# A change to a kernel

A Trainium2 kernel in Tile for eight cores. Each change is traced through the code before it is run; then its result is given, and at the end why.

## The inputs

From the reference program:

~~~python
kernel_name = 'mk_prb_d1_jaxref_r4_5e4d83'
~~~

The reference program's inputs, by name, type and shape, before any split over the cores:

~~~text
L0_attn_x: bfloat16 [2, 1024, 512]
L0_attn_Wq: bfloat16 [512, 512]
L0_attn_Wk: bfloat16 [512, 512]
L0_attn_Wv: bfloat16 [512, 512]
L0_attn_Wg: bfloat16 [512, 512]
L0_attn_Wo: bfloat16 [512, 512]
L0_attn_gamma: bfloat16 [512]
L0_attn_beta: bfloat16 [512]
L0_ffn_up_kernel: bfloat16 [512, 2048]
L0_ffn_up_bias: bfloat16 [2048]
L0_ffn_down_kernel: bfloat16 [2048, 512]
L0_ffn_down_bias: bfloat16 [512]
~~~

## The kernel

This version passes the check below.

~~~python
import concourse.bass as bass
import concourse.tile as tile
from concourse import mybir
BF = mybir.dt.bfloat16
F32 = mybir.dt.float32
I16 = mybir.dt.int16
A = mybir.AluOpType
ACT = mybir.ActivationFunctionType
X = mybir.AxisListType.X
D = 512
EPS = 1e-5
_CORES8 = ("core_a", "core_b", "hbm")
def input_shard_spec():
    head = (("core_b", "hbm"), None)
    return {
        "L0_attn_Wq": head,
        "L0_attn_Wk": head,
        "L0_attn_Wv": head,
        "L0_attn_Wg": head,
        "L0_ffn_up_kernel": (None, _CORES8),
        "L0_ffn_down_kernel": (_CORES8, None),
    }
def kernel(tc: tile.TileContext, ins: dict, outs: list) -> None:
    nc = tc.nc
    x = ins["L0_attn_x"]
    out = outs[0]
    V, S, P, T = nc.vector, nc.scalar, nc.gpsimd, nc.tensor
    with (
        tc.sbuf_pool(name="sb", bufs=1) as sb,
        tc.psum_pool(name="pm", bufs=2) as pm,
        tc.psum_pool(name="pt", bufs=2) as pt,
    ):
        def mk(shape, dt, name):
            return sb.tile(shape, dt, name=name)
        wup = mk([128, 8, 1024], BF, "wup")
        wdn = mk([128, 2, 8, 512], BF, "wdn")
        yr = mk([128, 8, 128], BF, "yr")
        gath = mk([128, 8, 2, 512], BF, "gath")
        with tc.collective(
            replica_groups=[list(range(8))],
            shared_outs=[wup[:], wdn[:], yr[:], gath[:]],
            sems=8,
        ) as cc:
            pid = nc.sync.partition_id()
            bidx = nc.sync.snap(pid // 4)
            up_n = mk([128, 4, 256], BF, "up_n")
            dn_n = mk([128, 2, 512], BF, "dn_n")
            nc.scalar.dma_start(out=up_n[:], in_=ins["L0_ffn_up_kernel"].rearrange("(k p) f -> p k f", p=128))
            wn = {}
            for nm in ("g", "v", "k", "q"):
                wn[nm] = mk([128, 512], BF, "wn_" + nm)
            def load_w(eng, nm):
                eng.dma_start(out=wn[nm][:], in_=ins["L0_attn_W" + nm][:, :])
            xb = mk([128, 8, 512], BF, "xb")
            def load_x(n0, n1):
                nc.sync.dma_start(
                    out=xb[:, n0:n1, :],
                    in_=x[bass.ds(bidx, 1), 128 * n0:128 * n1, :].rearrange("o (n p) d -> p (o n) d", p=128),
                )
            load_w(nc.scalar, "g")
            load_w(nc.scalar, "v")
            nc.scalar.preload_act_table_set("natural_log_exp_and_others")
            load_x(0, 2)
            load_x(2, 4)
            load_w(nc.sync, "k")
            load_w(nc.sync, "q")
            load_x(4, 8)
            nc.sync.dma_start(out=dn_n[:], in_=ins["L0_ffn_down_kernel"].rearrange("(k p) f -> p k f", p=128))
            xo = mk([128, 2, 512], BF, "xo")
            nc.sync.dma_start(
                out=xo[:], in_=x[:, bass.ds(pid * 128, 128), :].rearrange("b p d -> p b d"))
            ubr = mk([8, 256], BF, "ubr")
            gbr = mk([8, 128], BF, "gbr")
            cb = mk([3, 512], BF, "cb")
            nc.sync.dma_start(out=ubr[:], in_=ins["L0_ffn_up_bias"].rearrange("(r f) -> r f", r=8))
            nc.sync.dma_start(out=gbr[0:4, :], in_=ins["L0_attn_gamma"].rearrange("(r f) -> r f", r=4))
            nc.sync.dma_start(out=gbr[4:8, :], in_=ins["L0_attn_beta"].rearrange("(r f) -> r f", r=4))
            nc.sync.dma_start(out=cb[2:3, :], in_=ins["L0_ffn_down_bias"].rearrange("(r f) -> r f", r=1))
            wo_n = mk([128, 4, 512], BF, "wo_n")
            nc.sync.dma_start(out=wo_n[:], in_=ins["L0_attn_Wo"].rearrange("(k p) f -> p k f", p=128))
            ident = mk([128, 128], BF, "ident")
            P.memset(ident[:], 0.0)
            P.affine_select(out=ident[:], in_=ident[:], compare_op=A.not_equal, fill=1.0, base=0,
                            pattern=[[-1, 128]], channel_multiplier=1)
            L = mk([128, 4, 32], BF, "Lmat")
            Lc = mk([128, 4, 32], BF, "Lc")
            P.memset(L[:], 1.0)
            P.affine_select(out=L[:], in_=L[:], compare_op=A.is_ge, fill=0.0, base=0,
                            pattern=[[32, 4], [1, 32]], channel_multiplier=-1)
            P.affine_select(out=L[:], in_=L[:], compare_op=A.is_ge, fill=0.0, base=-16,
                            pattern=[[-32, 4], [0, 32]], channel_multiplier=1)
            P.affine_select(out=L[:], in_=L[:], compare_op=A.is_ge, fill=0.0, base=31,
                            pattern=[[32, 4], [0, 32]], channel_multiplier=-1)
            P.memset(Lc[:], -1.0)
            P.affine_select(out=Lc[:], in_=Lc[:], compare_op=A.is_gt, fill=0.0, base=0,
                            pattern=[[-32, 4], [-1, 32]], channel_multiplier=1)
            P.affine_select(out=Lc[:], in_=Lc[:], compare_op=A.is_ge, fill=0.0, base=15,
                            pattern=[[32, 4], [0, 32]], channel_multiplier=-1)
            P.affine_select(out=Lc[:], in_=Lc[:], compare_op=A.is_ge, fill=0.0, base=0,
                            pattern=[[-32, 4], [0, 32]], channel_multiplier=1)
            P.tensor_tensor(out=L[:], in0=L[:], in1=Lc[:], op=A.add)
            H = mk([128, 8], BF, "Hmat")
            P.memset(H[:], 1.0)
            P.affine_select(out=H[:], in_=H[:], compare_op=A.is_ge, fill=0.0, base=0,
                            pattern=[[-16, 8]], channel_multiplier=1)
            P.affine_select(out=H[:], in_=H[:], compare_op=A.is_ge, fill=0.0, base=15,
                            pattern=[[16, 8]], channel_multiplier=-1)
            cm = mk([128, 4, 32], I16, "cmask")
            P.memset(cm[:], 1)
            cmask = mk([128, 8, 32], I16, "cmask8")
            for g in range(4):
                P.affine_select(out=cm[32 * g:32 * g + 32, 0, :], in_=cm[32 * g:32 * g + 32, 0, :],
                                compare_op=A.is_ge, fill=0, base=0, pattern=[[1, 32]], channel_multiplier=-1)
            V.tensor_copy(cmask[:], cm[:, 0:1, :].to_broadcast([128, 8, 32]))
            onesm = mk([128, 128], BF, "onesm")
            P.memset(onesm[:], 1.0)
            Asb = mk([128, 4, 8, 32], BF, "Asb")
            V.memset(Asb[:], 0.0)
            nhalf = mk([128, 2], F32, "nhalf")
            P.memset(nhalf[:], -0.5)
            sel = mk([3, 128], BF, "sel")
            P.memset(sel[:], 1.0)
            P.memset(sel[0:1, :], 0.0)
            nmu = mk([3, 256], BF, "nmu")
            P.memset(nmu[:], 0.0)
            dfull = [mk([128, 32, 17], F32, f"dfull{i}") for i in range(2)]
            M = [mk([128, 32, 17], F32, f"M{i}") for i in range(2)]
            Ts = [mk([128, 32, 17], BF, f"T{i}") for i in range(2)]
            for i in range(2):
                V.memset(dfull[i][:, :, 16:17], 0.0)
                V.memset(M[i][:, :, 16:17], 0.0)
            def quant(pq, wt, G, tag):
                am = mk([128, G, 4], F32, tag + "am")
                g = G // len(pq)
                for k, part in enumerate(pq):
                    V.tensor_reduce(out=am[:, g * k:g * k + g], in_=part, axis=X, op=A.max, apply_absolute_value=True)
                    yield
                ab = mk([128, G, 4], BF, tag + "ab")
                V.tensor_scalar(out=ab[:], in0=am[:], scalar1=1e-30, scalar2=None, op0=A.max)
                yield
                sc4 = mk([128, G, 4], BF, tag + "sc4")
                V.tensor_scalar(out=sc4[:].bitcast(I16), in0=ab[:].bitcast(I16), scalar1=0x7F80, scalar2=None,
                                op0=A.bitwise_and)
                yield
                inv = mk([128, G, 4], BF, tag + "inv")
                V.tensor_scalar(out=inv[:].bitcast(I16), in0=sc4[:].bitcast(I16), scalar1=-1, scalar2=0x7F00 + 0x100,
                                op0=A.mult, op1=A.add)
                yield
                def over_rows(t):
                    return t[:].unsqueeze(2).to_broadcast([128, G, 32, 4])
                xs = mk([128, G, 32, 4], BF, tag + "xs")
                V.tensor_tensor(out=xs[:], in0=wt, in1=over_rows(inv), op=A.mult)
                yield
                pe = mk([128, G, 32, 4], BF, tag + "pe")
                V.tensor_scalar(out=pe[:].bitcast(I16), in0=xs[:].bitcast(I16), scalar1=0x7F80, scalar2=None,
                                op0=A.bitwise_and)
                yield
                V.tensor_scalar(out=xs[:].bitcast(I16), in0=xs[:].bitcast(I16), scalar1=1, scalar2=None,
                                op0=A.bitwise_or)
                yield
                V.tensor_scalar(out=pe[:], in0=pe[:], scalar1=1.0, scalar2=96.0, op0=A.max, op1=A.mult)
                yield
                V.tensor_tensor(out=xs[:], in0=xs[:], in1=pe[:], op=A.add)
                yield
                V.tensor_tensor(out=xs[:], in0=xs[:], in1=pe[:], op=A.subtract)
                yield
                V.tensor_scalar(out=xs[:], in0=xs[:], scalar1=6.0, scalar2=-6.0, op0=A.min, op1=A.max)
                yield
                sc = mk([128, G, 4], BF, tag + "sc")
                V.tensor_scalar(out=sc[:], in0=sc4[:], scalar1=0.25, scalar2=None, op0=A.mult)
                yield
                qf = mk([128, G, 128], BF, tag + "qf")
                V.tensor_tensor(out=qf[:].rearrange("p g (j b) -> p g j b", j=32), in0=xs[:],
                                in1=over_rows(sc), op=A.mult)
                yield qf
            def steps(g, n):
                for _ in range(n):
                    r = next(g)
                return r
            def evac(eng, out, in_):
                if eng is S:
                    S.copy(out=out, in_=in_)
                else:
                    eng.tensor_copy(out, in_)
            wT = mk([128, 4, 4, 128], BF, "wT")
            wT_at = {"q": 0, "k": 1, "v": 2, "g": 3}
            xT = mk([128, 4, 1024], BF, "xT")
            ss = mk([128, 8], F32, "ss")
            sx = mk([128, 8], F32, "sx")
            rs = mk([128, 8], F32, "rs")
            rs2 = mk([128, 8], F32, "rs2")
            m2 = mk([128, 8], F32, "m2")
            vt = mk([128, 8, 128], BF, "vt")
            ez = mk([128, 8, 128], F32, "ez")
            gt = mk([128, 8, 128], BF, "gt")
            ep = mk([128, 1024], BF, "ep")
            en = mk([128, 1024], BF, "en")
            q1 = mk([128, 1024], BF, "q1")
            k1 = mk([128, 1024], BF, "k1")
            kt_ = mk([128, 8, 128], BF, "k1t")
            hs = mk([128, 64], F32, "hs")
            mean = {}
            psum = {}
            def w_mean(nm):
                junk = mk([128, 512], BF, "junk" + nm)
                sm = mk([128, 1], F32, "wsum" + nm)
                S.activation(out=junk[:], in_=wn[nm][:], func=ACT.Copy, accum_out=sm[:])
                mean[nm] = mk([128, 1], BF, "wnm" + nm)
                S.activation(out=mean[nm][:], in_=sm[:], func=ACT.Copy, scale=-1.0 / D)
            def w_transpose(nm):
                p_w = pw.tile([128, 4, 128], F32, name="p_w", tag="w")
                for kt in range(4):
                    T.matmul(p_w[:, kt, :], lhsT=wn[nm][:, 128 * kt:128 * kt + 128], rhs=ident[:], start=True, stop=False)
                    T.matmul(p_w[:, kt, :], lhsT=mean[nm][:].to_broadcast([128, 128]), rhs=ident[:], start=False, stop=True)
                psum["w" + nm] = p_w
            def w_evac(nm):
                S.activation(out=wT[:, :, wT_at[nm], :], in_=psum["w" + nm][:], func=ACT.Copy,
                             scale=-1.0 if nm == "g" else 1.0)
            def x_transpose(n):
                p_x = pt.tile([128, 4, 128], BF, name="p_x", tag="tr")
                for kt in range(4):
                    T.transpose(p_x[:, kt, :], xb[:, n, 128 * kt:128 * kt + 128], ident[:])
                psum["x", n] = p_x
            def x_evac(n, eng):
                evac(eng, xT[:, :, 128 * n:128 * n + 128], psum["x", n][:])
            def gram(n0):
                p_gm = pw.tile([128, 2, 129], F32, name="p_gm", tag="w")
                for i in range(2):
                    for kt in range(4):
                        xs = xT[:, kt, 128 * (n0 + i):128 * (n0 + i) + 128]
                        T.matmul(p_gm[:, i, 0:128], lhsT=xs, rhs=xs, start=kt == 0, stop=kt == 3)
                    for kt in range(4):
                        xs = xT[:, kt, 128 * (n0 + i):128 * (n0 + i) + 128]
                        T.matmul(p_gm[:, i, 128:129], lhsT=xs, rhs=onesm[:, 0:1], start=kt == 0, stop=kt == 3)
                psum["gm", n0] = p_gm
            def gram_read(n0):
                for i in range(2):
                    n = n0 + i
                    dj = mk([128, 128], F32, f"dj{n}")
                    V.scalar_tensor_tensor(out=dj[:], in0=psum["gm", n0][:, i, 0:128], scalar=1.0 / D, in1=ident[:],
                                           op0=A.mult, op1=A.mult, accum_out=ss[:, n:n + 1])
                V.tensor_copy(sx[:, n0:n0 + 2], psum["gm", n0][:, :, 128])
            def halves(hf):
                return slice(512 * hf, 512 * hf + 512), slice(4 * hf, 4 * hf + 4)
            def rstd(hf):
                _, n4 = halves(hf)
                V.scalar_tensor_tensor(out=m2[:, n4], in0=sx[:, n4], scalar=1.0 / (D * D), in1=sx[:, n4],
                                       op0=A.mult, op1=A.mult)
                V.scalar_tensor_tensor(out=ss[:, n4], in0=ss[:, n4], scalar=EPS, in1=m2[:, n4], op0=A.add,
                                       op1=A.subtract)
                lv = mk([128, 4], F32, f"lv{hf}")
                S.activation(out=lv[:], in_=ss[:, n4], func=ACT.Ln)
                S.activation(out=rs[:, n4], in_=lv[:], func=ACT.Exp, scale=-0.5)
                V.scalar_tensor_tensor(out=rs2[:, n4], in0=rs[:, n4], scalar=32.0 ** -0.5, in1=rs[:, n4],
                                       op0=A.mult, op1=A.mult)
            def vg(n0):
                p_vg = pm.tile([128, 2, 256], F32, name="p_vg", tag="mm")
                for i in range(2):
                    n = n0 + i
                    for kt in range(4):
                        T.matmul(p_vg[:, i, :], lhsT=xT[:, kt, 128 * n:128 * n + 128],
                                 rhs=wT[:, kt, 2:4, :].rearrange("p a b -> p (a b)"), start=kt == 0, stop=kt == 3)
                psum["vg", n0] = p_vg
            def vg_read(n0):
                p_vg = psum["vg", n0]
                for i in range(2):
                    n = n0 + i
                    S.activation(out=ez[:, n, :], in_=p_vg[:, i, 128:256], func=ACT.Exp, scale=rs[:, n:n + 1])
                for i in range(2):
                    n = n0 + i
                    V.tensor_scalar(out=vt[:, n, :], in0=p_vg[:, i, 0:128], scalar1=rs2[:, n:n + 1], scalar2=None,
                                    op0=A.mult)
            def gate_clamp(hf):
                _, n4 = halves(hf)
                V.tensor_scalar(out=ez[:, n4, :], in0=ez[:, n4, :], scalar1=1e18, scalar2=None, op0=A.min)
            def gate(hf):
                _, n4 = halves(hf)
                S.activation(out=gt[:, n4, :], in_=ez[:, n4, :], func=ACT.Ln, bias=1.0)
            def decay(hf):
                p_b = pm.tile([128, 512], F32, name="p_b", tag="mm")
                for i in range(4):
                    T.matmul(p_b[:, 128 * i:128 * i + 128], lhsT=gt[:, 4 * hf + i, :],
                             rhs=L[:].rearrange("p a b -> p (a b)"), start=True, stop=True)
                p_h = pm.tile([128, 4, 8], F32, name="p_h", tag="mm")
                for i in range(4):
                    T.matmul(p_h[:, i, :], lhsT=gt[:, 4 * hf + i, :], rhs=H[:], start=True, stop=True)
                psum["b", hf] = p_b
                psum["h", hf] = p_h
            def decay_read(hf):
                sl, _ = halves(hf)
                S.activation(out=en[:, sl], in_=psum["b", hf][:], func=ACT.Exp, scale=1.0)
                S.activation(out=ep[:, sl], in_=psum["b", hf][:], func=ACT.Exp, scale=-1.0)
                V.tensor_copy(hs[:, 32 * hf:32 * hf + 32], psum["h", hf][:].rearrange("p a b -> p (a b)"))
            def qk(nm, hf):
                sl, _ = halves(hf)
                p_qk = (pm if hf else pw).tile([128, 512], F32, name="p_qk", tag="mm" if hf else "w")
                for kt in range(4):
                    T.matmul(p_qk[:], lhsT=wT[:, kt, wT_at[nm], :], rhs=xT[:, kt, sl], start=kt == 0, stop=kt == 3)
                psum[nm, hf] = p_qk
            def qk_read(nm, hf):
                sl, _ = halves(hf)
                dst, e = (k1, en) if nm == "k" else (q1, ep)
                V.scalar_tensor_tensor(out=dst[:, sl], in0=e[:, sl], scalar=1e30, in1=psum[nm, hf][:],
                                       op0=A.min, op1=A.mult)
            def k_transpose(hf):
                p_kt = pt.tile([128, 4, 128], BF, name="p_kt", tag="tr")
                for i in range(4):
                    n = 4 * hf + i
                    T.transpose(p_kt[:, i, :], k1[:, 128 * n:128 * n + 128], ident[:])
                psum["kt", hf] = p_kt
            def k_evac(hf):
                _, n4 = halves(hf)
                S.copy(out=kt_[:, n4, :], in_=psum["kt", hf][:])
            mvo = mk([128, 2, 2], F32, "mvo")
            rso = mk([128, 2], F32, "rso")
            r2 = mk([128, 2], F32, "r2")
            xnT = mk([128, 4, 256], BF, "xnT")
            def own_stats():
                for t in range(2):
                    st = mk([128, 6], F32, f"sto{t}")
                    V.bn_stats(out=st[:], in_=xo[:, t, :])
                    V.bn_aggr(out=mvo[:, t, :], in_=st[:])
                veo = mk([128, 2], F32, "veo")
                V.tensor_scalar(out=veo[:], in0=mvo[:, :, 1], scalar1=EPS, scalar2=None, op0=A.add)
                P.tensor_tensor(out=rso[:], in0=veo[:], in1=nhalf[:], op=A.pow)
                P.tensor_tensor(out=r2[:], in0=rso[:], in1=rso[:], op=A.mult)
            xn = [mk([128, 4, 32, 4], BF, f"xn{t}") for t in range(2)]
            def own_norm(t):
                V.tensor_scalar(out=xn[t][:], in0=xo[:, t, :].rearrange("p (k b j) -> p k j b", j=32, b=4),
                                scalar1=mvo[:, t, 0:1], scalar2=rso[:, t:t + 1], op0=A.subtract, op1=A.mult)
            def own_transpose(t):
                p_x = pt.tile([128, 4, 128], BF, name="p_xn", tag="tr")
                for i in range(4):
                    T.transpose(p_x[:, i, :], xn[t][:, i].rearrange("p a b -> p (a b)"), ident[:])
                psum["xn", t] = p_x
            def own_evac(t, eng):
                evac(eng, xnT[:, :, 128 * t:128 * t + 128], psum["xn", t][:])
            ub = mk([128, 16], F32, "ub")
            gf = mk([128, 4], F32, "gf")
            gb = mk([128, 4, 2], BF, "gb")
            woT = mk([128, 4, 512], BF, "woT")
            wgT = mk([128, 4, 512], BF, "wgT")
            ubp = mk([8, 2, 32, 4], BF, "ubp")
            def vectors():
                V.tensor_copy(ubp[:], ubr[:].rearrange("p (h b j) -> p h j b", j=32, b=4))
                p_g = pt.tile([128, 24], BF, name="p_g", tag="tr")
                for fh in range(2):
                    T.transpose(p_g[:, 8 * fh:8 * fh + 8], ubp[:, fh].rearrange("p a b -> p (a b)"), ident[0:8, 0:8])
                T.transpose(p_g[:, 16:24], gbr[:], ident[0:8, 0:8])
                V.tensor_copy(ub[:], p_g[:, 0:16])
                V.tensor_copy(gf[:], p_g[:, 16:20])
                V.tensor_copy(gb[:].rearrange("p c t -> p t c"), p_g[:, 16:24].rearrange("p (t c) -> p t c", t=2))
            def wo_transpose(ot):
                p_w = pt.tile([128, 4, 128], BF, name="p_wo", tag="tr")
                for ct in range(4):
                    T.transpose(p_w[:, ct, :], wo_n[:, ot, 128 * ct:128 * ct + 128], ident[:])
                psum["wo", ot] = p_w
            def wo_evac(ot, eng):
                evac(eng, woT[:, :, 128 * ot:128 * ot + 128], psum["wo", ot][:])
            def wo_gamma():
                for ct in range(4):
                    V.tensor_scalar(out=wgT[:, ct, :], in0=woT[:, ct, :], scalar1=gf[:, ct:ct + 1], scalar2=None,
                                    op0=A.mult)
            def wo_rows():
                p_c = pm.tile([2, 512], F32, name="p_c", tag="mm")
                for ct in range(4):
                    T.matmul(p_c[:], lhsT=gb[:, ct, :], rhs=woT[:, ct, :], start=ct == 0, stop=ct == 3)
                V.tensor_copy(cb[0:2, :], p_c[:])
            hT = mk([128, 16, 256], BF, "hT")
            def up(ft):
                r, fh = ft // 2, ft % 2
                p_u = pm.tile([128, 256], F32, name="p_u", tag="mm")
                for i in range(4):
                    o = i * 256 + fh * 128
                    T.matmul(p_u[:], lhsT=wup[:, r, o:o + 128], rhs=xnT[:, i, :], start=i == 0, stop=i == 3)
                S.activation(out=hT[:, ft, :], in_=p_u[:], func=ACT.Gelu_apprx_tanh,
                             bias=ub[:, 8 * fh + r:8 * fh + r + 1])
            warm = mk([128, 512], BF, "warm")
            with tc.manual_schedule(engines={mybir.EngineType.PE, mybir.EngineType.DVE, mybir.EngineType.Activation}):
                with tc.psum_pool(name="pw", bufs=2) as pw, tc.psum_pool(name="pq", bufs=2) as pq:
                    p_dummy = pm.tile([128, 512], F32, name="p_dummy", tag="mm")
                    def spin(n):
                        for _ in range(n):
                            T.matmul(p_dummy[:], lhsT=warm[:, 0:128], rhs=warm[:], start=True, stop=True)
                    V.memset(warm[:], 0.0)
                    spin(6)
                    wt_up = mk([128, 8, 32, 4], BF, "wt_up")
                    up_src = []
                    for nh in range(2):
                        p_up = pq.tile([128, 4, 128], BF, name="p_up", tag="q")
                        for kt in range(4):
                            T.transpose(p_up[:, kt, :], up_n[:, kt, 128 * nh:128 * nh + 128], ident[:])
                        up_src.append(p_up[:].rearrange("p g (b j) -> p g b j", j=32))
                    w_mean("g")
                    qu = quant(up_src, wt_up[:], 8, "u")
                    def up_copy(nh):
                        S.copy(out=wt_up[:, 4 * nh:4 * nh + 4].rearrange("p g j b -> p g b j"), in_=up_src[nh])
                    up_copy(1)
                    steps(qu, 1)
                    up_copy(0)
                    spin(2)
                    w_mean("v")
                    x_transpose(0)
                    x_transpose(1)
                    steps(qu, 4)
                    w_transpose("g")
                    x_evac(1, S)
                    steps(qu, 1)
                    x_evac(0, V)
                    w_transpose("v")
                    w_evac("g")
                    w_mean("k")
                    steps(qu, 1)
                    x_transpose(2)
                    x_transpose(3)
                    w_evac("v")
                    x_evac(3, S)
                    steps(qu, 2)
                    w_mean("q")
                    x_evac(2, V)
                    w_transpose("k")
                    steps(qu, 1)
                    x_transpose(4)
                    x_transpose(5)
                    w_evac("k")
                    x_evac(4, V)
                    steps(qu, 1)
                    x_evac(5, S)
                    w_transpose("q")
                    gram(0)
                    x_transpose(6)
                    x_transpose(7)
                    steps(qu, 1)
                    w_evac("q")
                    x_evac(7, S)
                    steps(qu, 1)
                    u_qf = steps(qu, 1)
                    gram(2)
                    gram_read(0)
                    x_evac(6, V)
                    pb_up = []
                    for i in range(2):
                        pb = pq.tile([128, 2, 256], BF, name="pb_up", tag="q")
                        for k in range(2):
                            for nh in range(2):
                                T.transpose(pb[:, k, 128 * nh:128 * nh + 128], u_qf[:, 4 * nh + 2 * i + k, :], ident[:])
                        pb_up.append(pb)
                    gram_read(2)
                    vg(0)
                    upq = mk([128, 4, 2, 32, 4], BF, "upq")
                    def up_pack(i, eng):
                        for k in range(2):
                            evac(eng, upq[:, 2 * i + k].rearrange("p h j b -> p h b j"),
                                 pb_up[i][:, k].rearrange("p (h b j) -> p h b j", j=32, h=2))
                    up_pack(0, S)
                    rstd(0)
                    up_pack(1, V)
                    inc_u = cc.remote_dma_broadcast_einops(
                        wup[:], upq[:].rearrange("p i h j b -> p (i h j b)"), remote_sem=cc.sems[0],
                        repeat="R p c -> S p R c")
                    cc.wait_inc(cc.sems[0], inc_u, acquire=[wup[:]])
                    vg(2)
                    vg_read(0)
                    gram(4)
                    gram(6)
                    vg_read(2)
                    gram_read(4)
                    gram_read(6)
                    gate_clamp(0)
                    gate(0)
                    rstd(1)
                    wt_dn = mk([128, 8, 32, 4], BF, "wt_dn")
                    p_dn = pq.tile([128, 8, 128], BF, name="p_dn", tag="q")
                    dn_src = p_dn[:].rearrange("p g (b j) -> p g b j", j=32)
                    for dq in range(4):
                        for fh in range(2):
                            T.transpose(p_dn[:, 2 * dq + fh, :], dn_n[:, fh, 128 * dq:128 * dq + 128], ident[:])
                    qd = [quant([dn_src[:, 4 * ch:4 * ch + 4]], wt_dn[:, 4 * ch:4 * ch + 4], 4, f"d{ch}")
                          for ch in range(2)]
                    vg(4)
                    own_stats()
                    decay(0)
                    vg_read(4)
                    vg(6)
                    decay_read(0)
                    qk("k", 0)
                    qk("q", 0)
                    vg_read(6)
                    gate_clamp(1)
                    gate(1)
                    qk_read("k", 0)
                    own_norm(0)
                    qk_read("q", 0)
                    own_norm(1)
                    for ch in range(2):
                        S.copy(out=wt_dn[:, 4 * ch:4 * ch + 4].rearrange("p g j b -> p g b j"),
                               in_=dn_src[:, 4 * ch:4 * ch + 4])
                    steps(qd[0], 4)
                    steps(qd[1], 4)
                    k_transpose(0)
                    k_evac(0)
                y = [mk([128, 8, 2, 32], BF, f"y{i}") for i in range(2)]
                with tc.psum_pool(name="pg", bufs=1) as pg:
                    GL = pg.tile([128, 4, 2, 8, 32], F32, name="GL")
                    def chunks(hf):
                        for c in range(16 * hf, 16 * hf + 16):
                            for h in range(4):
                                yield c, c // 4, c % 4, slice(32 * (c % 4), 32 * (c % 4) + 32), slice(32 * h, 32 * h + 32), h
                    def state_decay(hf):
                        hv = hs[:, 32 * hf:32 * hf + 32].rearrange("p (c t) -> p c t", t=2)
                        ds = mk([128, 16], F32, f"ds{hf}")
                        if hf == 0:
                            V.tensor_tensor(out=ds[:, 0:15], in0=hv[:, 0:15, 1], in1=hv[:, 1:16, 0], op=A.add)
                            V.tensor_copy(ds[:, 15:16], hv[:, 15, 1:2])
                        else:
                            V.tensor_tensor(out=ds[:, 1:16], in0=hv[:, 0:15, 1], in1=hv[:, 1:16, 0], op=A.add)
                            V.tensor_copy(ds[:, 0:1], hv[:, 0, 0:1])
                        dd = mk([128, 16], F32, f"dd{hf}")
                        S.activation(out=dd[:], in_=ds[:], func=ACT.Exp, scale=-1.0)
                        P.tensor_copy(dfull[hf][:, :, 0:16], dd[:].unsqueeze(1).to_broadcast([128, 32, 16]))
                    def scores(hf):
                        for c, n, s, sp, hp, h in chunks(hf):
                            cs = slice(32 * c, 32 * c + 32)
                            T.matmul(GL[sp, h, 0, n, :], lhsT=k1[hp, cs], rhs=q1[hp, cs], start=True, stop=True)
                    def states(hf):
                        for c, n, s, sp, hp, h in chunks(hf):
                            T.matmul(GL[hp, s, 1, n, :], lhsT=kt_[sp, n, hp], rhs=vt[sp, n, hp], start=True, stop=True)
                    def states_read(hf):
                        if hf == 0:
                            S.copy(out=M[0][:, :, 0:16].rearrange("p v (n s) -> p s n v", s=4), in_=GL[:, :, 1, 0:4])
                        else:
                            o = M[1][:, :, 1:17].rearrange("p v (n s) -> p s n v", s=4)
                            S.copy(out=o[:, 0:3], in_=GL[:, 0:3, 1, 4:8])
                            S.copy(out=o[:, 3, 0:3], in_=GL[:, 3, 1, 4:7])
                    def scan(hf):
                        if hf:
                            V.tensor_copy(M[1][:, :, 0], Ts[0][:, :, 15])
                        V.tensor_tensor_scan(out=Ts[hf][:].rearrange("p a b -> p (a b)"),
                                             data0=M[hf][:].rearrange("p a b -> p (a b)"),
                                             data1=dfull[hf][:].rearrange("p a b -> p (a b)"), initial=0.0,
                                             op0=A.add, op1=A.mult)
                    def mask(hf):
                        n4 = slice(4 * hf, 4 * hf + 4)
                        V.copy_predicated(Asb[:, :, n4], cmask[:, 0:4].unsqueeze(1).to_broadcast([128, 4, 4, 32]),
                                          GL[:, :, 0, n4])
                    def intra(hf):
                        for c, n, s, sp, hp, h in chunks(hf):
                            T.matmul(GL[hp, s, 0, n, :], lhsT=vt[sp, n, hp], rhs=Asb[sp, h, n, :],
                                     start=n == 4 * hf, stop=False)
                        p_k = pt.tile([1, 1], F32, name="p_k", tag="tr")
                        tc.keep_in_program_order(
                            T.matmul(p_k[:], lhsT=onesm[:, 0:1], rhs=onesm[:, 0:1], start=True, stop=True))
                        mark = mk([1, 1], F32, f"mark{hf}")
                        return S.copy(out=mark[:], in_=p_k[:])
                    def inter(hf, marked):
                        for c, n, s, sp, hp, h in chunks(hf):
                            if c == 0:
                                continue
                            st = Ts[0][hp, :, c - 1] if hf == 0 else Ts[1][hp, :, c - 16]
                            m = T.matmul(GL[hp, s, 0, n, :], lhsT=st, rhs=q1[hp, 32 * c:32 * c + 32], start=False,
                                         stop=n == 4 * hf + 3)
                            if c - 16 * hf <= 4:
                                tc.add_manual_dep(m.ins, marked.ins.name, mybir.DependencyInfo(
                                    mybir.DependencyClass.Sync, mybir.DependencyReason.DATA),
                                    reason="row tiles of one bank in turn")
                    def y_read(hf):
                        n4 = slice(4 * hf, 4 * hf + 4)
                        for i, eng in ((0, S), (1, V)):
                            evac(eng, y[i][:, n4].rearrange("p n s t -> p s n t"), GL[:, 2 * i:2 * i + 2, 0, n4])
                    state_decay(0)
                    decay(1)
                    scores(0)
                    decay_read(1)
                    state_decay(1)
                    states(0)
                    states_read(0)
                    mask(0)
                    qk("k", 1)
                    scan(0)
                    qk("q", 1)
                    m0 = intra(0)
                    qk_read("k", 1)
                    qk_read("q", 1)
                    own_transpose(0)
                    inter(0, m0)
                    own_transpose(1)
                    k_transpose(1)
                    k_evac(1)
                    own_evac(0, S)
                    own_evac(1, V)
                    vectors()
                    scores(1)
                    states(1)
                    y_read(0)
                    states_read(1)
                    mask(1)
                    scan(1)
                    up(0)
                    up(1)
                    m1 = intra(1)
                    up(2)
                    up(3)
                    inter(1, m1)
                    steps(qd[0], 8)
                    d_qf = [steps(qd[0], 1), None]
                    y_read(1)
                inc_y = 0
                for i in range(2):
                    inc_y += cc.remote_dma_broadcast_einops(
                        yr[:, :, 64 * i:64 * i + 64], y[i][:].rearrange("p n s t -> p (n s t)"),
                        remote_sem=cc.sems[3], rearrange="R p (S t) -> S p R t")
                cc.wait_inc(cc.sems[3], inc_y, acquire=[yr[:]])
                with tc.psum_pool(name="po", bufs=1) as po:
                    dnq = [mk([128, 512], BF, f"dnq{ch}") for ch in range(2)]
                    inc_d = [None, None]
                    def dn_send(ch):
                        pb = pt.tile([128, 2, 256], BF, name="pb_dn", tag="tr")
                        for fh in range(2):
                            for dq in range(2):
                                T.transpose(pb[:, fh, 128 * dq:128 * dq + 128], d_qf[ch][:, 2 * dq + fh, :], ident[:])
                        S.copy(out=dnq[ch][:], in_=pb[:].rearrange("p a b -> p (a b)"))
                        inc_d[ch] = cc.remote_dma_broadcast_einops(wdn[:, ch], dnq[ch][:], remote_sem=cc.sems[1 + ch],
                                                                   repeat="R p c -> S p R c")
                    dn_send(0)
                    up(4)
                    d_qf[1] = steps(qd[1], 9)
                    up(5)
                    up(6)
                    dn_send(1)
                    for ot in range(4):
                        wo_transpose(ot)
                        wo_evac(ot, S)
                        up(7 + ot)
                    wo_gamma()
                    wo_rows()
                    ysq = mk([128, 8, 128], BF, "ysq")
                    V.tensor_tensor(out=ysq[:], in0=yr[:], in1=yr[:], op=A.mult)
                    up(11)
                    p_m = pt.tile([1, 256], F32, name="p_m", tag="tr")
                    p_s = pt.tile([128, 2, 2], F32, name="p_s", tag="tr")
                    for t in range(2):
                        for j in range(4):
                            T.matmul(p_m[:, 128 * t:128 * t + 128], lhsT=onesm[:, 0:1], rhs=yr[:, 4 * t + j, :],
                                     start=j == 0, stop=j == 3)
                        for k, src in enumerate((yr, ysq)):
                            for j in range(4):
                                T.matmul(p_s[:, k, t:t + 1], lhsT=src[:, 4 * t + j, :], rhs=onesm[:, 0:1],
                                         start=j == 0, stop=j == 3)
                    V.tensor_scalar(out=nmu[0:1, :], in0=p_m[:], scalar1=-1.0 / D, scalar2=None, op0=A.mult)
                    ms = mk([128, 2, 2], F32, "ms")
                    V.tensor_scalar(out=ms[:], in0=p_s[:], scalar1=1.0 / D, scalar2=None, op0=A.mult)
                    var = mk([128, 2], F32, "var")
                    V.tensor_tensor(out=var[:], in0=ms[:, 0, :], in1=ms[:, 0, :], op=A.mult)
                    V.tensor_tensor(out=var[:], in0=ms[:, 1, :], in1=var[:], op=A.subtract)
                    V.tensor_tensor(out=var[:], in0=var[:], in1=r2[:], op=A.mult)
                    V.tensor_scalar(out=var[:], in0=var[:], scalar1=EPS, scalar2=None, op0=A.add)
                    ry = mk([128, 2], F32, "ry")
                    P.tensor_tensor(out=ry[:], in0=var[:], in1=nhalf[:], op=A.pow)
                    V.tensor_tensor(out=ry[:], in0=ry[:], in1=rso[:], op=A.mult)
                    for ft in range(12, 16):
                        up(ft)
                    att = mk([128, 2, 512], F32, "att")
                    for t in range(2):
                        p_o = po.tile([128, 512], F32, name=f"p_o{t}")
                        for j in range(4):
                            T.matmul(p_o[:], lhsT=yr[:, 4 * t + j, :], rhs=wgT[:, j, :], start=j == 0, stop=False)
                        T.matmul(p_o[:], lhsT=nmu[:, 128 * t:128 * t + 128], rhs=cb[:], start=False, stop=True)
                        V.scalar_tensor_tensor(out=att[:, t, :], in0=p_o[:], scalar=ry[:, t:t + 1], in1=xo[:, t, :],
                                               op0=A.mult, op1=A.add)
                    res = mk([128, 2, 512], BF, "res")
                    p_d = [po.tile([128, 512], F32, name=f"p_d{t}") for t in range(2)]
                    for ch in range(2):
                        cc.wait_inc(cc.sems[1 + ch], inc_d[ch], acquire=[wdn[:, ch]])
                        cs = slice(256 * ch, 256 * ch + 256)
                        for t in range(2):
                            T.matmul(p_d[t][:, cs], lhsT=sel[:], rhs=cb[:, cs], start=True, stop=False)
                            for r in range(8):
                                for fh in range(2):
                                    T.matmul(p_d[t][:, cs], lhsT=hT[:, 2 * r + fh, 128 * t:128 * t + 128],
                                             rhs=wdn[:, ch, r, 256 * fh:256 * fh + 256], start=False,
                                             stop=r == 7 and fh == 1)
                            V.tensor_tensor(out=res[:, t, cs], in0=p_d[t][:, cs], in1=att[:, t, cs], op=A.add)
                            k = 2 * ch + t
                            inc_o = cc.remote_dma_broadcast_einops(gath[:, :, t, cs], res[:, t, cs],
                                                                   remote_sem=cc.sems[4 + k], repeat="R p c -> S p R c")
                            cc.wait_inc(cc.sems[4 + k], inc_o, acquire=[gath[:, :, t, cs]])
                            nc.sync.dma_start(out=out[t, :, cs].rearrange("(r p) d -> p r d", p=128),
                                              in_=gath[:, :, t, cs])
~~~

## The check

Each version is built for the chip and then run in the instruction-level simulator with its race detector on. The run must end, and the outputs must be finite and agree with the reference within bounds. A version can fail by a data race, a semaphore race, a deadlock, NaN or inf, wrong values, a read of memory that it has not written, or a refusal by the build. The simulator fills memory that was never written with NaN and refuses most reads of bytes that still belong to an earlier tile. Tile gives a tile its slot at its first write; tiles of one tag take their slots in the order in which the code first writes them, while other ready work may be reordered; a deadlock over slots is found when the kernel is built. The race detector takes semaphore waits and drains, with what follows from them, as order. Queue order serves between TensorE's matmuls and transposes, except in the row-tile case below; on another engine it does not order a compute instruction's write after an earlier compute instruction's read, whatever the distance. It also counts as data races, when nothing orders them, two engines on one PSUM bank and 32-partition quadrant, reads included; two matmuls from different row tiles of one tiling mode into one bank and quadrant; and two Pool instructions in which different Q7 cores both read or both write the same 16 partitions, the cores being counted from each operand's start partition. A wait on an engine's compute instruction covers its earlier compute instructions. Most reads of SBUF or PSUM bytes last written under another tensor's name are refused, padding included.

## Change 1, to the kernel above

~~~diff
--- before.py
+++ after.py
@@ -242,17 +242,13 @@
                 V.tensor_copy(sx[:, n0:n0 + 2], psum["gm", n0][:, :, 128])
             def halves(hf):
                 return slice(512 * hf, 512 * hf + 512), slice(4 * hf, 4 * hf + 4)
-            def rstd(hf):
-                _, n4 = halves(hf)
-                V.scalar_tensor_tensor(out=m2[:, n4], in0=sx[:, n4], scalar=1.0 / (D * D), in1=sx[:, n4],
-                                       op0=A.mult, op1=A.mult)
-                V.scalar_tensor_tensor(out=ss[:, n4], in0=ss[:, n4], scalar=EPS, in1=m2[:, n4], op0=A.add,
-                                       op1=A.subtract)
-                lv = mk([128, 4], F32, f"lv{hf}")
-                S.activation(out=lv[:], in_=ss[:, n4], func=ACT.Ln)
-                S.activation(out=rs[:, n4], in_=lv[:], func=ACT.Exp, scale=-0.5)
-                V.scalar_tensor_tensor(out=rs2[:, n4], in0=rs[:, n4], scalar=32.0 ** -0.5, in1=rs[:, n4],
-                                       op0=A.mult, op1=A.mult)
+            def rstd():
+                V.scalar_tensor_tensor(out=m2[:], in0=sx[:], scalar=1.0 / (D * D), in1=sx[:], op0=A.mult, op1=A.mult)
+                V.scalar_tensor_tensor(out=ss[:], in0=ss[:], scalar=EPS, in1=m2[:], op0=A.add, op1=A.subtract)
+                lv = mk([128, 8], F32, "lv")
+                S.activation(out=lv[:], in_=ss[:], func=ACT.Ln)
+                S.activation(out=rs[:], in_=lv[:], func=ACT.Exp, scale=-0.5)
+                V.scalar_tensor_tensor(out=rs2[:], in0=rs[:], scalar=32.0 ** -0.5, in1=rs[:], op0=A.mult, op1=A.mult)
             def vg(n0):
                 p_vg = pm.tile([128, 2, 256], F32, name="p_vg", tag="mm")
                 for i in range(2):
@@ -281,7 +277,7 @@
                 for i in range(4):
                     T.matmul(p_b[:, 128 * i:128 * i + 128], lhsT=gt[:, 4 * hf + i, :],
                              rhs=L[:].rearrange("p a b -> p (a b)"), start=True, stop=True)
-                p_h = pm.tile([128, 4, 8], F32, name="p_h", tag="mm")
+                p_h = pt.tile([128, 4, 8], F32, name="p_h", tag="tr")
                 for i in range(4):
                     T.matmul(p_h[:, i, :], lhsT=gt[:, 4 * hf + i, :], rhs=H[:], start=True, stop=True)
                 psum["b", hf] = p_b
@@ -290,10 +286,12 @@
                 sl, _ = halves(hf)
                 S.activation(out=en[:, sl], in_=psum["b", hf][:], func=ACT.Exp, scale=1.0)
                 S.activation(out=ep[:, sl], in_=psum["b", hf][:], func=ACT.Exp, scale=-1.0)
+            def half_sums(hf):
                 V.tensor_copy(hs[:, 32 * hf:32 * hf + 32], psum["h", hf][:].rearrange("p a b -> p (a b)"))
             def qk(nm, hf):
                 sl, _ = halves(hf)
-                p_qk = (pm if hf else pw).tile([128, 512], F32, name="p_qk", tag="mm" if hf else "w")
+                pool, tag = {("k", 0): (pw, "w"), ("q", 0): (pw, "w"), ("k", 1): (pm, "mm"), ("q", 1): (pt, "tr")}[nm, hf]
+                p_qk = pool.tile([128, 512], F32, name="p_qk", tag=tag)
                 for kt in range(4):
                     T.matmul(p_qk[:], lhsT=wT[:, kt, wT_at[nm], :], rhs=xT[:, kt, sl], start=kt == 0, stop=kt == 3)
                 psum[nm, hf] = p_qk
@@ -398,7 +396,7 @@
                     up_copy(1)
                     steps(qu, 1)
                     up_copy(0)
-                    spin(2)
+                    spin(1)
                     w_mean("v")
                     x_transpose(0)
                     x_transpose(1)
@@ -427,6 +425,14 @@
                     steps(qu, 1)
                     x_evac(5, S)
                     w_transpose("q")
+                    wt_dn = mk([128, 8, 32, 4], BF, "wt_dn")
+                    p_dn = pq.tile([128, 8, 128], BF, name="p_dn", tag="q")
+                    dn_src = p_dn[:].rearrange("p g (b j) -> p g b j", j=32)
+                    for dq in range(4):
+                        for fh in range(2):
+                            T.transpose(p_dn[:, 2 * dq + fh, :], dn_n[:, fh, 128 * dq:128 * dq + 128], ident[:])
+                    qd = [quant([dn_src[:, 4 * ch:4 * ch + 4]], wt_dn[:, 4 * ch:4 * ch + 4], 4, f"d{ch}")
+                          for ch in range(2)]
                     gram(0)
                     x_transpose(6)
                     x_transpose(7)
@@ -436,67 +442,59 @@
                     steps(qu, 1)
                     u_qf = steps(qu, 1)
                     gram(2)
+                    x_evac(6, V)
                     gram_read(0)
-                    x_evac(6, V)
                     pb_up = []
                     for i in range(2):
-                        pb = pq.tile([128, 2, 256], BF, name="pb_up", tag="q")
+                        pb = (pq, pt)[i].tile([128, 2, 256], BF, name="pb_up", tag=("q", "tr")[i])
                         for k in range(2):
                             for nh in range(2):
                                 T.transpose(pb[:, k, 128 * nh:128 * nh + 128], u_qf[:, 4 * nh + 2 * i + k, :], ident[:])
                         pb_up.append(pb)
+                    gram(4)
                     gram_read(2)
+                    gram(6)
                     vg(0)
+                    vg(2)
                     upq = mk([128, 4, 2, 32, 4], BF, "upq")
                     def up_pack(i, eng):
                         for k in range(2):
                             evac(eng, upq[:, 2 * i + k].rearrange("p h j b -> p h b j"),
                                  pb_up[i][:, k].rearrange("p (h b j) -> p h b j", j=32, h=2))
                     up_pack(0, S)
-                    rstd(0)
                     up_pack(1, V)
                     inc_u = cc.remote_dma_broadcast_einops(
                         wup[:], upq[:].rearrange("p i h j b -> p (i h j b)"), remote_sem=cc.sems[0],
                         repeat="R p c -> S p R c")
                     cc.wait_inc(cc.sems[0], inc_u, acquire=[wup[:]])
-                    vg(2)
-                    vg_read(0)
-                    gram(4)
-                    gram(6)
-                    vg_read(2)
                     gram_read(4)
                     gram_read(6)
+                    rstd()
+                    qk("k", 0)
+                    steps(qd[0], 2)
+                    vg_read(0)
+                    vg(4)
+                    vg_read(2)
+                    vg(6)
                     gate_clamp(0)
+                    qk("q", 0)
+                    vg_read(4)
                     gate(0)
-                    rstd(1)
-                    wt_dn = mk([128, 8, 32, 4], BF, "wt_dn")
-                    p_dn = pq.tile([128, 8, 128], BF, name="p_dn", tag="q")
-                    dn_src = p_dn[:].rearrange("p g (b j) -> p g b j", j=32)
-                    for dq in range(4):
-                        for fh in range(2):
-                            T.transpose(p_dn[:, 2 * dq + fh, :], dn_n[:, fh, 128 * dq:128 * dq + 128], ident[:])
-                    qd = [quant([dn_src[:, 4 * ch:4 * ch + 4]], wt_dn[:, 4 * ch:4 * ch + 4], 4, f"d{ch}")
-                          for ch in range(2)]
-                    vg(4)
-                    own_stats()
-                    decay(0)
-                    vg_read(4)
-                    vg(6)
-                    decay_read(0)
-                    qk("k", 0)
-                    qk("q", 0)
                     vg_read(6)
                     gate_clamp(1)
+                    decay(0)
+                    decay_read(0)
                     gate(1)
+                    steps(qd[1], 2)
+                    half_sums(0)
+                    decay(1)
+                    steps(qd[0], 2)
+                    steps(qd[1], 2)
                     qk_read("k", 0)
-                    own_norm(0)
-                    qk_read("q", 0)
-                    own_norm(1)
                     for ch in range(2):
                         S.copy(out=wt_dn[:, 4 * ch:4 * ch + 4].rearrange("p g j b -> p g b j"),
                                in_=dn_src[:, 4 * ch:4 * ch + 4])
-                    steps(qd[0], 4)
-                    steps(qd[1], 4)
+                    qk_read("q", 0)
                     k_transpose(0)
                     k_evac(0)
                 y = [mk([128, 8, 2, 32], BF, f"y{i}") for i in range(2)]
@@ -568,33 +566,36 @@
                         for i, eng in ((0, S), (1, V)):
                             evac(eng, y[i][:, n4].rearrange("p n s t -> p s n t"), GL[:, 2 * i:2 * i + 2, 0, n4])
                     state_decay(0)
-                    decay(1)
+                    qk("k", 1)
                     scores(0)
+                    states(0)
                     decay_read(1)
+                    half_sums(1)
                     state_decay(1)
-                    states(0)
+                    own_stats()
                     states_read(0)
                     mask(0)
-                    qk("k", 1)
+                    qk("q", 1)
+                    qk_read("k", 1)
                     scan(0)
-                    qk("q", 1)
+                    k_transpose(1)
                     m0 = intra(0)
-                    qk_read("k", 1)
                     qk_read("q", 1)
+                    k_evac(1)
+                    own_norm(0)
+                    own_norm(1)
+                    inter(0, m0)
+                    scores(1)
+                    states(1)
+                    states_read(1)
                     own_transpose(0)
-                    inter(0, m0)
                     own_transpose(1)
-                    k_transpose(1)
-                    k_evac(1)
+                    y_read(0)
+                    mask(1)
+                    scan(1)
                     own_evac(0, S)
                     own_evac(1, V)
                     vectors()
-                    scores(1)
-                    states(1)
-                    y_read(0)
-                    states_read(1)
-                    mask(1)
-                    scan(1)
                     up(0)
                     up(1)
                     m1 = intra(1)
~~~

### Trace

**Step 1. The hunks, in order.**
- `rstd()` loses its half argument. It works on all of `m2`, `ss`, `rs`, `rs2` `[128, 8]`, with a new `lv` `[128, 8]`.
- `p_h` moves from pool `pm`, tag "mm", to `pt`, tag "tr".
- `half_sums` is split out of `decay_read`.
- `qk` picks pool and tag by name: k0 and q0 use "w", k1 uses "mm", q1 uses "tr".
- `spin(2)` becomes `spin(1)`.
- `wt_dn`, `p_dn` and `qd` move to just after `w_transpose("q")`.
- `x_evac(6, V)` goes ahead of `gram_read(0)`, the second `pb_up` goes to "tr", and all grams come earlier.
- The gate, decay and quantization calls are reordered. `own_norm` moves to the later phase.
- In the GL phase, `qk("k", 1)`, `states(0)`, `k_transpose(1)`, `scores(1)`, `states(1)`, `states_read(1)`, the own transposes and `vectors()` move.

**Step 2. rstd.** `ss` columns 0..7 come from `gram_read(0)`, `(2)`, `(4)` and `(6)`, as does `sx`. All four precede `rstd()`. `vg_read(0)` reads `rs` and `rs2` after it. Nothing unwritten is read.

**Step 3. Tag "q", two slots.** The order is `p_up`0, `p_up`1, `p_dn`, `pb_up`0. The two `up_copy` calls and the first two reduces read both `p_up` tiles long before `p_dn`. `p_dn` is `8*128` BF, 2 KiB, one bank. Its reads are the reduces in `steps(qd[..], 2)` and the two `S.copy` calls, all inside the block. Slots suffice.

**Step 4. Generator counts.** One part gives 13 yields. `qd[0]` takes 2+2, then 8+1, which is 13; `qd[1]` takes 2+2, then 9. The xs step is the fifth, after `S.copy` fills `wt_dn`. For `qu` the total stays 14, ending on `qf`.

**Step 5. Tag "w".** After `p_w` q come gm0, gm2, gm4, gm6, k0, q0. gm4 needs `gram_read(0)` and gm6 needs `gram_read(2)`; both wait only on earlier PE work. k0 needs `gram_read(4)` and q0 needs `gram_read(6)`. VectorE reaches these without needing k0 or q0. No cycle.

**Step 6. Tag "mm".** The order is dummy, vg0, vg2, vg4, vg6, b0, b1, k1. vg4 waits for `vg_read(0)` and vg6 for `vg_read(2)`. b0 waits for `vg_read(4)`, b1 for `vg_read(6)`, and k1 for `decay_read(0)`. Each reader depends only on earlier matmuls.

**Step 7. Tag "tr".** The order is x6, x7, pb1, h0, h1, kt0, q1, kt1, `p_k`0, xn0, xn1, `p_g`. Can `p_k`0 get a slot, since `qk_read("q", 1)` is written after `intra(0)`? VectorE runs `qk_read("k", 1)`, `scan(0)`, `qk_read("q", 1)`, and none of them needs `p_k`. The q1 bank is therefore freed while PE stands at `p_k`. After that ScalarE makes the mark, then `k_evac(1)`; these free the slots of `p_k` and kt1 for xn0 and xn1. Progress continues; no deadlock.

**Step 8. half_sums.** `half_sums(0)` precedes `state_decay(0)`, and `half_sums(1)` precedes `state_decay(1)`. Each writes its 32 columns of `hs` before `ds` reads them.

**Step 9. GL geometry.** `GL` is `[128, 4, 2, 8, 32]` F32. One value of the second index spans 2·8·32·4 = 2048 bytes, one bank. The row tile of each group writing bank b, quadrant q is as follows.
- `scores`: `GL[sp, h, 0, n, :]` from `k1[hp, cs]`; bank h, row tile h, so row tile b.
- `states`: `GL[hp, s, 1, n, :]` from `kt_[sp, n, hp]`; bank s, row tile s, so row tile b.
- `intra`: `GL[hp, s, 0, n, :]` from `vt[sp, n, hp]`; row tile s, so row tile b.
- `inter`: `GL[hp, s, 0, n, :]` from `Ts[0][hp, :, c - 1]`; bank s, quadrant h, row tile h, so row tile q.

Scores, states and intra agree with each other. Only `inter` differs, whenever q is not b. All are 32-row by 32-column matmuls, one tiling mode.

**Step 10. Before inter(0).** The first matmuls of `inter(0, m0)`, c up to 4, carry a manual dependency on `marked`, the ScalarE copy of `p_k`. That copy waits on a matmul issued after all of `intra(0)`, so everything earlier on PE is complete. This side is ordered.

**Step 11. After inter(0): what orders `scores(1)` behind it?** PE now runs `inter(0, m0)`, `scores(1)`, `states(1)`, with nothing between. The last trip of inter is c = 15, s = 3: bank 3, quadrants 0..3, row tiles 0..3. The first trip of scores is c = 16, s = 0: h = 3 writes bank 3, quadrant 0, from row tile 3. The inter matmul with c = 15, h = 0 writes bank 3, quadrant 0, from row tile 0. These are different row tiles, one bank and quadrant, at disjoint columns n = 3 and n = 4.

**Step 12. Candidate waits.** `scores(1)` reads `k1` and `q1` half 1, written by `qk_read("k", 1)` and `qk_read("q", 1)`. Those wait on `qk` matmuls issued before `intra(0)`, not on inter. Bank-level waits on `mask(0)` and `states_read(0)` likewise concern readers from before `intra(0)`. `states(1)` waits on `k_evac(1)`, but `k_transpose(1)` now stands before `intra(0)`, so it covers no inter matmul. `y_read(0)`, which does wait on inter, comes after `states(1)`. Scores allocate no new slot that would bring a wait.

**Step 13. The earlier order, for contrast.** There `own_transpose(1)` and `k_transpose(1)` followed `inter(0, m0)`. The kt1 tile needed a "tr" slot, freed by `own_evac(1, V)`, which waited on a PE transpose issued after inter. PE thus waited for inter's completion before reaching `scores(1)`. The diff removes this incidental chain.

**Step 14. Does queue order suffice?** The Trainium skill's PSUM page says that different row tiles cannot access the same bank at the same time, and that software must synchronise them; two such writes raise a collision. The check makes the same exception to TensorE queue order. Nothing in the printed code waits here, and the manual dependency covers only `inter`'s own start.

**Step 15. Remaining places.** `own_norm` follows `own_stats`, and its outputs precede `own_transpose`. `inter(1, m1)` is guarded by `m1`, and later PE work does not write GL. `cmask`, `Asb` and the `M` edges are unchanged.

**Step 16. Weighing.** Slot orders and counts close. The unsynchronised pair `inter(0, m0)` and `scores(1)` stands on every schedule, since PE order is fixed. The forecast is a data race in PSUM across row tiles.

Verdict before the run: it fails with a data race (chance of passing: 5 in 100).

### Result

The version failed with a data race.

~~~text
concourse.bass_interp.WorkerRaceCondition: Worker process crashed during simulation: 2 (exit code 1), 3 (exit code 1), 4 (exit code 1), 6 (exit code 1), 8 (exit code 1)
Worker 2 raised bass_rust.PsumBankConflict: PSUM bank conflict (core 1): PE WRITE(GL_622) and the earlier PE WRITE(GL_622) both use PSUM bank 5, partitions 0-31, and nothing orders them: the earlier instruction is PE instruction #946 and engine PE is only synchronized with PE instructions through #848. PSUM collision: two Tensor Engine matmuls from different row tiles (stationary operands at SBUF partitions 0 and 32, tiling mode 32x32) write the same PSUM bank quadrant (partitions 0-31 and 0-31) without ordering. The PE array runs different row tiles of one tiling mode concurrently; on trn2 th [cut]
Prior Instruction I-915 :  PE Matmult out=[dt.float32@GL_622_set+608:[[2048, 32], [1, 32]]] in=[dt.bfloat16@q1_201_set+416:[[1024, 32], [1, 32]], dt.bfloat16@T0_183_set+12:[[544, 32], [17, 32]]] start_tensor_calc=False stop_tensor_calc=True tile_size=(32, 32) tile_position=(0, 0) ldweights=False  layer=timed_kernel
Current Instruction I-928 :  PE Matmult out=[dt.float32@GL_622_set+640:[[2048, 32], [1, 32]]] in=[dt.bfloat16@q1_201_set+33280:[[1024, 32], [1, 32]], dt.bfloat16@k1_202_set+33280:[[1024, 32], [1, 32]]] start_tensor_calc=True stop_tensor_calc=True tile_size=(32, 32) tile_position=(32, 0) ldweights=False  layer=timed_kernel
Prior Instruction Traceback:
File "kernel.py", line 587, in kernel
inter(0, m0)
File "kernel.py", line 558, in inter
m = T.matmul(GL[hp, s, 0, n, :], lhsT=st, rhs=q1[hp, 32 * c:32 * c + 32], start=False,
Fil
~~~

## Trying a fix

Step 11 found it. Prior I-915, instruction #946, is `inter(0, m0)` at c=13, h=0 (offset 608, row tile 0); current I-928 is `scores(1)` at c=16, h=1 (offset 640, row tile 32). Both write bank 5, partitions 0-31; PE is synchronized only through #848.

~~~diff
--- before.py
+++ after.py
@@ -517,8 +517,12 @@
                         S.activation(out=dd[:], in_=ds[:], func=ACT.Exp, scale=-1.0)
                         P.tensor_copy(dfull[hf][:, :, 0:16], dd[:].unsqueeze(1).to_broadcast([128, 32, 16]))
-                    def scores(hf):
+                    def scores(hf, marked=None):
                         for c, n, s, sp, hp, h in chunks(hf):
                             cs = slice(32 * c, 32 * c + 32)
-                            T.matmul(GL[sp, h, 0, n, :], lhsT=k1[hp, cs], rhs=q1[hp, cs], start=True, stop=True)
+                            m = T.matmul(GL[sp, h, 0, n, :], lhsT=k1[hp, cs], rhs=q1[hp, cs], start=True, stop=True)
+                            if marked is not None and c - 16 * hf < 4:
+                                tc.add_manual_dep(m.ins, marked.ins.name, mybir.DependencyInfo(
+                                    mybir.DependencyClass.Sync, mybir.DependencyReason.DATA),
+                                    reason="row tiles of one bank in turn")
                     def states(hf):
                         for c, n, s, sp, hp, h in chunks(hf):
@@ -546,8 +550,10 @@
                             T.matmul(GL[hp, s, 0, n, :], lhsT=vt[sp, n, hp], rhs=Asb[sp, h, n, :],
                                      start=n == 4 * hf, stop=False)
+                        return pe_mark(f"mark{hf}")
+                    def pe_mark(name):
                         p_k = pt.tile([1, 1], F32, name="p_k", tag="tr")
                         tc.keep_in_program_order(
                             T.matmul(p_k[:], lhsT=onesm[:, 0:1], rhs=onesm[:, 0:1], start=True, stop=True))
-                        mark = mk([1, 1], F32, f"mark{hf}")
+                        mark = mk([1, 1], F32, name)
                         return S.copy(out=mark[:], in_=p_k[:])
                     def inter(hf, marked):
@@ -586,5 +592,6 @@
                     own_norm(1)
                     inter(0, m0)
-                    scores(1)
+                    m01 = pe_mark("mark01")
+                    scores(1, m01)
                     states(1)
                     states_read(1)
~~~

The new `p_k` matmul follows all of `inter(0, m0)`; ScalarE waits for it, and the first `scores(1)` matmuls wait for that copy, so `states(1)` behind them is ordered too. The extra "tr" tile needs a slot that `k_evac(1)` or the first mark frees, both fed by earlier PE work, so no cycle arises. The remaining risk is a second fault elsewhere in the reordered phase that this race hid. Chance of passing: 86 in 100.

The patched version passed the check.

The pass confirms that a wait between `inter(0, m0)` and `scores(1)` was what this version lacked; it was not run on a chip. The patch cures the fault: PE now waits for a ScalarE copy made after the last `inter(0, m0)` matmul. It gives up overlap between those groups, even where their row tiles agree, and holds `scores(1)` behind `k_evac(1)`. The change's moves stay. No other printed pair needs the same mend.

## Why change 1 failed

The rule comes from the message and the Trainium skill's PSUM page: writes from two row tiles of one tiling mode into one bank and quadrant must be synchronised by software, even at disjoint columns. That page measures error 1004 at four or more fp32 columns per matmul; these write 32, so a chip is exposed when they overlap (not run). Before the change, the wait for a "tr" slot at `k_transpose(1)` likely protected these lines.

The trace in hindsight. Steps 9, 11 and 12 decided it: the row-tile table, the pair and the missing wait. Step 11's pair, c=15, h=0 against c=16, h=3 in bank 3, is a sibling of the pair that the message reports.

Step 1 is false in "all grams come earlier": only `gram(4)` and `gram(6)` move up; the `gram(0)` and `gram(2)` lines stay. Nothing later rests on it.

Step 13's slot chain is an inference about which slot Tile frees; the printed order supports it, since ScalarE had `k_evac(1)` ahead of `own_evac(0, S)`, which left only `own_evac(1, V)` to free a slot for kt1. The patched version, which keeps the moved early block, supports the closings on slots and counts.

To carry over. When PE work is reordered around matmuls that share a PSUM bank and quadrant, tabulate row tile per bank and quadrant for each group. Then check whether a moved instruction, such as a transpose or an evacuation, carried the only wait separating two groups with different row tiles of one tiling mode.
